# Starting the first routed-expert block before the last shared down-projection, with scratch buffers relocated and PSUM banks for the last chunk rearranged

A Trainium2 kernel in raw Bass, reviewed for correctness before it was run.

## The reference

~~~python
import numpy as np
import jax
import jax.numpy as jnp
def _softmax(x, axis=-1):
    return jax.nn.softmax(x, axis=axis)
def _gelu(x):
    return jax.nn.gelu(x, approximate=True)
def _silu(x):
    return jax.nn.silu(x)
def _sigmoid(x):
    return jax.nn.sigmoid(x)
def _layernorm(x, axis=-1, eps=1e-05):
    m = jnp.mean(x, axis=axis, keepdims=True)
    v = jnp.var(x, axis=axis, keepdims=True)
    return (x - m) / jnp.sqrt(v + eps)
def _scatter_add(tgt, idx, src, axis=0):
    return tgt.at[idx].add(src)
def _segment_sum(src, seg, n):
    return jax.ops.segment_sum(src, seg, n)
kernel_name = 'mk_prb_d1_jaxref_r4_2e98cc'
def setup_inputs(seed: int=0):
    np.random.seed(seed)
    _w = jnp.asarray
    def _L0_attn_setup():
        import jax, jax.numpy as jnp
        import numpy as np
        import math
        DIM_EMB = 256
        KSQRT = math.sqrt(DIM_EMB)
        key = jax.random.key(seed)
        ks = jax.random.split(key, 7)
        b, t, e, d = (4, 1024, DIM_EMB, 256)
        s = 1.0 / math.sqrt(e)
        return {'x': jax.random.normal(ks[0], (b, t, e), dtype=jnp.float32), 'Wq': jax.random.normal(ks[1], (d, e), dtype=jnp.float32) * s, 'bq': jax.random.normal(ks[2], (d,), dtype=jnp.float32) * s, 'Wk': jax.random.normal(ks[3], (d, e), dtype=jnp.float32) * s, 'bk': jax.random.normal(ks[4], (d,), dtype=jnp.float32) * s, 'Wv': jax.random.normal(ks[5], (d, e), dtype=jnp.float32) * s, 'bv': jax.random.normal(ks[6], (d,), dtype=jnp.float32) * s}
    _L0_attn_in = _L0_attn_setup()
    def _L0_ffn_setup():
        import jax, jax.numpy as jnp
        import numpy as np
        DIM = 256
        MOE_HID = 128
        SHARED_HID = 512
        N_EXPERTS = 16
        TOP_K = 2
        NORM_TOPK_PROB = True
        key = jax.random.key(seed)
        ks = jax.random.split(key, 9)
        s = 0.02
        x = jax.random.normal(ks[0], (2, 256, DIM), dtype=jnp.float32)
        Wg = jax.random.normal(ks[1], (N_EXPERTS, DIM), dtype=jnp.float32) * s
        We_gate = jax.random.normal(ks[2], (N_EXPERTS, MOE_HID, DIM), dtype=jnp.float32) * s
        We_up = jax.random.normal(ks[3], (N_EXPERTS, MOE_HID, DIM), dtype=jnp.float32) * s
        We_down = jax.random.normal(ks[4], (N_EXPERTS, DIM, MOE_HID), dtype=jnp.float32) * s
        Ws_gate = jax.random.normal(ks[5], (SHARED_HID, DIM), dtype=jnp.float32) * s
        Ws_up = jax.random.normal(ks[6], (SHARED_HID, DIM), dtype=jnp.float32) * s
        Ws_down = jax.random.normal(ks[7], (DIM, SHARED_HID), dtype=jnp.float32) * s
        Wsg = jax.random.normal(ks[8], (1, DIM), dtype=jnp.float32) * s
        return {'x': x, 'Wg': Wg, 'We_gate': We_gate, 'We_up': We_up, 'We_down': We_down, 'Ws_gate': Ws_gate, 'Ws_up': Ws_up, 'Ws_down': Ws_down, 'Wsg': Wsg}
    _L0_ffn_in = _L0_ffn_setup()
    _d = {'L0_attn_x': _L0_attn_in['x'], 'L0_attn_Wq': _L0_attn_in['Wq'], 'L0_attn_bq': _L0_attn_in['bq'], 'L0_attn_Wk': _L0_attn_in['Wk'], 'L0_attn_bk': _L0_attn_in['bk'], 'L0_attn_Wv': _L0_attn_in['Wv'], 'L0_attn_bv': _L0_attn_in['bv'], 'L0_ffn_Wg': _L0_ffn_in['Wg'], 'L0_ffn_We_gate': _L0_ffn_in['We_gate'], 'L0_ffn_We_up': _L0_ffn_in['We_up'], 'L0_ffn_We_down': _L0_ffn_in['We_down'], 'L0_ffn_Ws_gate': _L0_ffn_in['Ws_gate'], 'L0_ffn_Ws_up': _L0_ffn_in['Ws_up'], 'L0_ffn_Ws_down': _L0_ffn_in['Ws_down'], 'L0_ffn_Wsg': _L0_ffn_in['Wsg']}
    _x0 = _d['L0_attn_x']
    _d['L0_attn_x'] = jax.random.normal(jax.random.fold_in(jax.random.key(seed), 1), (4, 1024, 256), dtype=_x0.dtype)
    del _x0
    return _d
def reference(L0_attn_x, L0_attn_Wq, L0_attn_bq, L0_attn_Wk, L0_attn_bk, L0_attn_Wv, L0_attn_bv, L0_ffn_Wg, L0_ffn_We_gate, L0_ffn_We_up, L0_ffn_We_down, L0_ffn_Ws_gate, L0_ffn_Ws_up, L0_ffn_Ws_down, L0_ffn_Wsg):
    def _L0_attn_ref(x, Wq, bq, Wk, bk, Wv, bv):
        import jax, jax.numpy as jnp
        import numpy as np
        import math
        DIM_EMB = 256
        KSQRT = math.sqrt(DIM_EMB)
        q = jnp.einsum('bte,de->btd', x, Wq) + bq
        k = jnp.einsum('bte,de->btd', x, Wk) + bk
        v = jnp.einsum('bte,de->btd', x, Wv) + bv
        dot = jnp.einsum('bqd,bkd->bqk', q, k) / KSQRT
        p = jax.nn.softmax(dot, axis=-1)
        z = jnp.einsum('bqk,bkd->bqd', p, v)
        return z
    def _L0_ffn_ref(x, Wg, We_gate, We_up, We_down, Ws_gate, Ws_up, Ws_down, Wsg):
        import jax, jax.numpy as jnp
        import numpy as np
        DIM = 256
        MOE_HID = 128
        SHARED_HID = 512
        N_EXPERTS = 16
        TOP_K = 2
        NORM_TOPK_PROB = True
        B, S, D = x.shape
        xt = x.reshape(-1, D)
        gates = jax.nn.softmax(xt @ Wg.T, axis=-1)
        scores, inds = jax.lax.top_k(gates, TOP_K)
        if NORM_TOPK_PROB:
            scores = scores / jnp.sum(scores, axis=-1, keepdims=True)
        g = jnp.einsum('td,ehd->teh', xt, We_gate)
        u = jnp.einsum('td,ehd->teh', xt, We_up)
        h = jax.nn.silu(g) * u
        y_all = jnp.einsum('teh,edh->ted', h, We_down)
        y_sel = jnp.take_along_axis(y_all, inds[:, :, None], axis=1)
        y = jnp.sum(y_sel * scores[:, :, None], axis=1)
        shared = jax.nn.silu(xt @ Ws_gate.T) * (xt @ Ws_up.T) @ Ws_down.T
        y = y + jax.nn.sigmoid(xt @ Wsg.T) * shared
        return y.reshape(B, S, D)
    x = L0_attn_x
    xn = _layernorm(x, axis=-1)
    x = x + _L0_attn_ref(xn, L0_attn_Wq, L0_attn_bq, L0_attn_Wk, L0_attn_bk, L0_attn_Wv, L0_attn_bv) + _L0_ffn_ref(xn, L0_ffn_Wg, L0_ffn_We_gate, L0_ffn_We_up, L0_ffn_We_down, L0_ffn_Ws_gate, L0_ffn_Ws_up, L0_ffn_Ws_down, L0_ffn_Wsg)
    return x
_drawn_inputs = setup_inputs
def setup_inputs(seed=0):
    import zlib
    import numpy as np
    out = dict(_drawn_inputs(seed))
    spreads = {}
    factors = {'L0_attn_bq': 47.474,
     'L0_attn_bk': 64.0,
     'L0_ffn_Wg': 7.174,
     'L0_ffn_We_gate': 6.738,
     'L0_ffn_We_up': 6.659,
     'L0_ffn_We_down': 6.641,
     'L0_ffn_Ws_gate': 4.715,
     'L0_ffn_Ws_up': 4.671,
     'L0_ffn_Ws_down': 4.686,
     'L0_ffn_Wsg': 8.0,
     'L0_attn_Wq': 3.081,
     'L0_attn_Wk': 2.711,
     'L0_attn_bv': 3.711}
    for name, (base, spread) in spreads.items():
        noise = np.random.default_rng([zlib.crc32(name.encode()), seed]).standard_normal(out[name].shape)
        drawn = base * np.exp(spread * noise) if base else spread * noise
        out[name] = jnp.asarray(drawn.astype(out[name].dtype))
    for name, factor in factors.items():
        out[name] = (out[name] * factor).astype(out[name].dtype)
    return out
~~~

## The kernel before

This version passed the check below.

Parts that the change does not touch are left out, as marked.

~~~python
from contextlib import ExitStack
import numpy as np
import concourse.bass as bass
from concourse import mybir
F32 = mybir.dt.float32
F32R = mybir.dt.float32r
BF16 = mybir.dt.bfloat16
F16 = mybir.dt.float16
I32 = mybir.dt.int32
U32 = mybir.dt.uint32
ALU = mybir.AluOpType
ACT = mybir.ActivationFunctionType
X = mybir.AxisListType.X
P = 128
NB, NT, D = 4, 1024, 256
TILES = NB * NT // P
BT = NT // P
KD = D // P
NE, HID = 16, 128
SH = 512
SJ = SH // P
TOPK = 2
CT = 4
CHUNK = CT * P
NCH = TILES // CT
GROUPS = NCH
KT = NT // P
BLOCKS = TOPK * TILES + NE
PAIRS = BLOCKS // 2
RC = NE + 2
RLO = 32
EPS = 1e-5
XR = 4
YR = 3
PR = 3
BANK = 512
MAPPED = 4
MAPS = TILES // MAPPED
MIDDLE = TILES * P // 2
HI, LO = 0, 1
PASSES = ((HI, HI), (HI, LO), (LO, HI))
def shape_constants():
# ... lines 43 to 53 left out
    f = np.concatenate([
        np.eye(P, dtype=np.float32),
        np.tile(np.arange(NE, dtype=np.float32), (P, 1)),
        np.tile((np.arange(NE)[None, :] <= np.arange(NE)[:, None]).reshape(-1).astype(np.float32), (P, 1)),
        np.tile(np.arange(P, dtype=np.float32), (P, 1)),
# ... lines 59 to 62 left out
AWAY = range(2, 6)
QT = TILES // 4
PER = P // NE
ROOTS = ((0,), (1,), (2, 3), (4, 5, 6, 7))
ORDER = (0, 1, 2, 3, 4, 5, 12, 6, 13, 7, 15, 8, 9, 14, 10, 11)
ON_DVE = (5, 7, *range(9, NE))
ON_POOL = tuple(n for n in range(NE) if n not in ON_DVE)
def plan():
# ... lines 71 to 132 left out
        25: ([("slot_sums",), ("slots", 0), ("slots", 1)], [("expert_split", 6)], []),
        26: ([], [("slot_parts",)], []),
        27: ([], [], [("slot_hots", 0), ("slot_hots", 1), ("blocks", 0)]),
        28: ([("expert_split", 7)], [], []),
        30: ([("slot_hots", 2)], [], []),
        31: ([("rows_map", 0), ("rows_map", 1)], [], []),
        32: ([("expert_split", 8)], [("expert_split", 9)], []),
        34: ([], [("slot_hots", 3), ("slot_hots", 4)], []),
        35: ([("rows_map", 2)], [], []),
        36: ([("rows_map", 3), ("slot_hots", 5), ("rows_map", 4), ("slot_hots", 6)], [], []),
        38: ([], [("expert_split", 10)], []),
        39: ([], [("rows_map", 5)], []),
        40: ([("blocks", 1), ("rows_map", 6), ("expert_split", 11)], [], []),
        41: ([], [("slot_hots", 7)], []),
        43: ([("expert_split", 12), ("rows_map", 7), ("rows_known",)], [], []),
        44: ([], [("pair_scores",), ("expert_split", 13)], []),
        45: ([], [("expert_split", 14)], [("expert_split", 15)]),
        47: ([], [], [("row_slots",)]),
    }
    for n, (part, c, m) in enumerate(shared):
        if n + 2 == len(shared):
            steps += [("blk_load", b) for b in range(XR)] + [("blk_turn", 0), ("blk_turn", 1)]
        part(c, m, *beside.get(n, ([], [], [])))
    steps.append(("qkv_load",))
    beside = {5: ("qkv_split", 0), 6: ("qkv_split", 1), 7: ("qkv_split", 2), 9: ("mix", 0), 10: ("mix", 1),
              11: ("mix_bias",), 13: ("keys_load", 0)}
    for b in range(PAIRS + 2):
        if b < PAIRS:
            steps.append(("blk_gate_up", b))
        if 0 < b <= PAIRS:
            steps.append(("blk_hidden", b - 1))
        if b > 1:
            steps.append(("blk_down", b - 2))
        if b + 2 < PAIRS:
            steps.append(("blk_turn", b + 2))
        if b + XR < PAIRS:
            steps.append(("blk_load", b + XR))
        if b in beside:
            steps.append(beside[b])
        if 3 <= b < 3 + TILES:
            steps.append(("bias_in", b - 3))
    def split(kind, b, u):
        return [(kind, b, u), (kind + "_split", b, u)]
    def scores(g, pair):
        return [("scores", g, pair), ("scores_copy", g, pair)]
    def weigh(n):
        return [("weigh", n), ("weigh_sum", n)]
    def rows(i):
        return [("rows_in", i), *([("gather", i + YR)] if i + YR < TILES else [])]
# ... lines 182 to 264 left out
def build(nc, x, bv, Wqkv, bqk_in, Wr, We, Ws, const_f, const_b, out):
# ... lines 266 to 269 left out
    with ctx:
        top = [(nc.sbuf_base + 63) // 64 * 64]
        def region(nbytes):
            at = top[0]
            top[0] += (nbytes + 31) // 32 * 32
# ... lines 275 to 282 left out
        EWC = 3 * D
        PART = 4 * KD * NT
        VC = D + 2
# ... lines 286 to 290 left out
        XTC = 4 * 2 * KD * CHUNK
# ... lines 292 to 302 left out
        xn = [at("xn0", r_xn, [P, CT, D]), at("xn1", place_of(4) + len(AWAY) * XTC, [P, CT, D])]
        logits_sb = at("logits_sb", place_of(12), [P, TILES, RC])
        router = at("router", place_of(11) + 1024, [P, KD, P], F32R)
        logits_t = at("logits_t", place_of(12) + 2560, [P, BANK])
        shift_w = at("shift_w", place_of(11) + 2048, [P, KD, D])
        router_f = at("router_f", place_of(11) + 5120, [P, KD, RC])
        places16 = at("places16", place_of(11) + 5376, [P, P], F16)
        bq_wide = at("bq_wide", place_of(11) + 2048 + 4 * KD * D, [P, KD, P])
        top8 = at("top8", place_of(13), [P, TILES, 8])
        idx8 = at("idx8", place_of(13) + 1024, [P, TILES, 8], U32)
        hot = at("hot", place_of(13) + 2048, [P, 3, TILES, NE], BF16)
        tot_b = at("tot_b", place_of(13) + 5120, [P, TILES * NE // P, P], BF16)
        blk_tmp = at("blk_tmp", place_of(14), [P, BLOCKS, NE])
        cb_before = at("cb_before", place_of(15), [P, TILES * NE // P, TILES * NE], BF16)
        slot_tmp = at("slot_tmp", place_of(15) + 4096, [P, TILES, NE])
        place_hot = at("place_hot", place_of(10), [P, 2, MAPPED * TOPK, P], F16)
        block_hot = at("block_hot", place_of(10) + 2 * 2 * MAPPED * TOPK * P,
                       [P, 2, MAPPED * TOPK, BLOCKS], F16)
        slot_blk16 = at("slot_blk16", place_of(11) + 512, [P, TILES, TOPK], F16)
        blk_x = at("blk_x", r_xn, [P, XR, 2, D])
        blk_xT = at("blk_xT", r_xt, [P, 2, 2, 2 * KD * P], F32R)
        blk_sil = at("blk_sil", r_h, [P, 2, 2, HID])
        blk_h = at("blk_h", r_h + 2048, [P, 2, 2, HID])
        blk_hT = at("blk_hT", r_h + 4096, [P, 2, 2, 2 * P], F32R)
        blk_y = at("blk_y", r_h + 8192, [P, XR, 2, D])
        w_mix, w_v = (at(n, r_w + i * 4 * 2 * KD * D, [P, 2, KD, D], F32R) for i, n in enumerate(("w_mix", "w_v")))
        wqk = at("wqk", r_w + 4 * 4 * KD * D, [P, 2, 2, KD, D], F32R)
        xbT = [[at("xbT_hi", r_w + 4 * 4 * KD * D, [P, KD, NT], F32R),
                at("xbT_lo", r_xt + 4 * 2 * 2 * 2 * KD * P, [P, KD, NT], F32R)],
               [at("xbT_hi1", r_ew + 2 * PART, [P, KD, NT], F32R), at("xbT_lo1", r_ew + 3 * PART, [P, KD, NT], F32R)]]
        r_xr = r_w + 4 * 4 * KD * D + PART
        qT = at("qT", r_ew, [P, 2, KD, NT], F32R)
        vv = at("vv", r_ew + 4 * PART, [P, 2, 2, BT, VC], F32R)
        r_pT = r_ew + 4 * PART + 4 * 2 * 2 * BT * VC
        pT = [*(at(f"pT{n}", r_pT + n * PART, [P, 2, NT], F32R) for n in range(CT - 1)),
              at(f"pT{CT - 1}", r_xr, [P, 2, NT], F32R)]
        scored_t = at("scored_t", r_h, [P, KT, CHUNK])
        top_keys = at("top_keys", r_h + 4 * KT * CHUNK, [P, 2, CHUNK])
        r_late = r_h + 4 * (KT + 2) * CHUNK
        probs_f = [at("probs_f0", r_pT + 3 * PART, [P, KT, P]), at("probs_f1", r_late, [P, KT, P]),
                   at("probs_f2", r_xn + 4 * YR * 2 * D, [P, KT, P])]
        less_wide = at("less_wide", r_pT + 3 * PART + 4 * NT, [P, CT, P])
        rows_y = at("rows_y", r_xn, [P, YR, 2, D])
        cf = own("cf", [P, P + NE + NE * NE + P + TILES])
        ident = cf[:, 0:P]
        iota_e = cf[:, P:P + NE]
        tri_e = cf[:, P + NE:P + NE + NE * NE]
        iota_p = cf[:, P + NE + NE * NE:P + NE + NE * NE + P]
        iota_b = iota_p[:, 0:BLOCKS]
        token = cf[:, P + NE + NE * NE + P:P + NE + NE * NE + P + TILES]
        cb = own("cb", [P, P + 2 + NE], BF16)
        earlier = cb[:, 0:P]
        ones = cb[:, P:P + 1]
        same_e = cb[:, P + 2:P + 2 + NE]
        CB = P + 2 + NE
        sil = own("sil", [P, 2, BANK])
        moments = own("moments", [P, TILES, 2])
        bn_stats_out = own("bn_stats_out", [P, TILES, 6])
        var_q = own("var_q", [P, TILES])
        root_var = own("root_var", [P, TILES])
        root_table = own("root_table", [P, 1])
        quotient = own("quotient", [P, TILES])
        negm = own("negm", [P, TILES])
        std = own("std", [P, TILES])
        rstd = own("rstd", [P, TILES])
        ek = own("ek", [P, TOPK, TILES])
        gap = own("gap", [P, TILES])
        score = own("score", [P, 3, TILES])
        slotf = own("slotf", [P, TOPK, TILES])
        slot = own("slot", [P, TOPK, TILES], U32)
        slot_i = own("slot_i", [P, 2, TOPK, TILES], I32)
        slot_blk = own("slot_blk", [P, TOPK, TILES])
        slot_place = own("slot_place", [P, TILES, TOPK], F16)
        row_f = own("row_f", [P, BLOCKS])
        row = own("row", [P, BLOCKS], U32)
        nblk_i = own("nblk_i", [P, 2, NE], I32)
        nblk = own("nblk", [P, 3, NE])
# ... lines 380 to 392 left out
        ps = ctx.enter_context(nc.psum_tensor("ps", [P, 8, BANK], F32))
        rows = nc.dram_tensor("rows", (TILES * P, D), F32, kind="Internal").ap()
        rows_t = rows.rearrange("(c p n) d -> p c n d", p=P, n=CT)
        keys = nc.dram_tensor("keys", (NCH, P, 2, KD, CHUNK), F32, kind="Internal").ap()
        ytab = nc.dram_tensor("ytab", (BLOCKS * P, D), F32, kind="Internal").ap()
        x_t = x.rearrange("(c p n) d -> p c n d", p=P, n=CT)
        out_t = out.rearrange("(c p n) d -> p c n d", p=P, n=CT)
        SCALE = float(D) ** -0.5
        def sem(name):
            return ctx.enter_context(nc.semaphore(name))
# ... lines 403 to 450 left out
        TURNS = KD * NCH
        ROUTED = {"ek": 2, "gap": 3, "hot": 6, "totals": 7, "summed": 14, "slots": 18, "blocks": 21}
        Y_LAST = 16 * (PAIRS // XR)
        ROWS_LAST = 16 * (NCH // 2)
        LAST_SUMS = range(TILES - CT - 2, TILES - 2)
# ... lines 456 to 463 left out
        def split_waits(e, last):
            for done, made in ((expert_lo_p, ON_POOL), (expert_lo_v, ON_DVE)):
                n = sum(1 for m in made if m <= last)
                if n:
                    e.wait_ge(done, n)
        def xT_of(c):
            return xT_away[c - AWAY[0]] if c in AWAY else xT_room[c % 2]
        def normed(e, c, n, done):
            i = CT * c + n
            e.tensor_scalar(xn[c % 2][:, n, :], acc[:, i, :], moments[:, i, 0:1], rstd[:, i:i + 1],
                            ALU.subtract, ALU.mult).then_inc(done, 1)
        def normed_away(c):
            return 2 if c == 0 else 0
# ... lines 477 to 482 left out
        def sync_program(e):
            def load_x(c):
                e.dma_start(acc[:, CT * c:CT * c + CT, :], x_t[:, c, :, :]).then_inc(x_loaded[c], 16)
            def load_gate_up(j):
                e.dma_start(stage_gu[:, j, :], Ws[:, j * BANK:(j + 1) * BANK]).then_inc(shared_loaded[j], 16)
            def load_expert(n):
                e.dma_start(stage_e[:, n % 2, :], We[ORDER[n]]).then_inc(expert_loaded[n % 2], 16)
# ... lines 490 to 555 left out
        def pool_program(e):
            e.memset(zero[:, :], 0.0).then_inc(zero_made, 1)
            e.memset(router[:, :, :].bitcast(F32), 0.0).then_inc(router_blank, 1)
            for kind, *a in steps:
# ... lines 560 to 589 left out
                elif kind == "gather":
                    i, r = a[0], a[0] % YR
                    if i == 0:
                        e.wait_ge(slot_parted, 10)
                        for s in y_stored:
                            e.wait_ge(s, Y_LAST)
                        e.wait_ge(blk_turned, PAIRS)
                    if i >= YR:
                        e.wait_ge(moe_added, TOPK * (i - YR + 1))
# ... lines 599 to 603 left out
        def tensor_program(e):
            def product(dst, stationary, moving, done, steps=KD):
                n, total = 0, steps * len(PASSES)
                for k in range(steps):
                    for p, q in PASSES:
                        ins = e.matmul(dst, stationary(p, k), moving(q, k), start=(n == 0), stop=(n == total - 1))
                        n += 1
                ins.then_inc(done, 1)
            def turn(dst, srcs, done):
                for n, s in enumerate(srcs):
                    ins = e.transpose(dst[:, n * P:(n + 1) * P], s, ident)
                ins.then_inc(done, 1)
            def turn_bank(who):
                bank, prev = before[who]
# ... lines 618 to 639 left out
            def ring_banks(who):
                r, prev = before[who]
                if prev is None and r == 0:
                    e.wait_ge(blk_xT_lo, PAIRS)
                elif prev is None:
                    e.wait_ge(blk_hidden, PAIRS)
                elif prev[0] == "heads":
                    e.wait_ge(head_lo, 2 * nth[prev])
# ... lines 648 to 655 left out
            for kind, *a in steps:
# ... lines 657 to 664 left out
                elif kind == "row_shift":
# ... lines 666 to 672 left out
                    for k in range(KD):
                        ins = e.matmul(ps[:, bank, 2:3], bq_wide[:, k, :], bqk[:, 1, k:k + 1],
                                       start=(k == 0), stop=(k == KD - 1))
                    ins.then_inc(shift_summed, 1)
                elif kind == "logits":
                    c = a[0]
# ... lines 679 to 682 left out
                    for k in range(KD):
                        for q in (HI, LO):
                            ins = e.matmul(ps[:, bank, :], router[:, k, :], xT_of(c)[:, q, k, :], start=(at == 0),
                                           stop=(at == 2 * KD - 1))
                            at += 1
                    ins.then_inc(summed_t, 1)
                elif kind == "logits_turn":
                    c = a[0]
                    e.wait_ge(logits_t_copied, c + 1)
                    bank = turn_bank(("logits_turn", c))
                    for n in range(CT):
                        ins = e.transpose(ps[:, bank, n * P:(n + 1) * P], logits_t[:, n * P:(n + 1) * P], ident)
                    ins.then_inc(logits_made, 1)
                elif kind == "gate_up":
                    c, j = a
                    at = SJ * c + j
                    bg, bu = 2 + 2 * (at % 2), 3 + 2 * (at % 2)
                    if j == 0:
                        e.wait_ge(xT_lo, KD * (c + 1))
                    if c == 0:
                        e.wait_ge(shared_lo, j + 1)
                    if at >= 2:
                        e.wait_ge(hidden, at - 1)
                    product(ps[:, bg, :], lambda p, k: shared_w[:, p, j * BANK + k * P:j * BANK + (k + 1) * P],
                            lambda q, k: xT_of(c)[:, q, k, :], gate)
                    product(ps[:, bu, :], lambda p, k: shared_w[:, p, j * BANK + (KD + k) * P:j * BANK + (KD + k + 1) * P],
                            lambda q, k: xT_of(c)[:, q, k, :], up)
                elif kind == "down":
                    c, m = a
                    b, prev = 6 + m, before[("down", c, m)][1]
                    if (c, m) == (0, 0):
                        e.wait_ge(shift_made, 2)
                        e.wait_ge(shared_lo, 6)
                    if prev is not None:
                        e.wait_ge(shared_added, 2 * nth[prev])
                    for n in (2 * m, 2 * m + 1):
                        at, total = 0, SJ * len(PASSES)
                        for j in range(SJ):
                            if n == 0:
                                e.wait_ge(hT_lo, SJ * c + j + 1)
                            for p, q in PASSES:
                                ins = e.matmul(ps[:, b, (n % 2) * D:(n % 2 + 1) * D], hT[:, p, j, n * P:(n + 1) * P],
                                               shared_w[:, q, 2 * KD * SH + j * D:2 * KD * SH + (j + 1) * D],
                                               start=(at == 0), stop=(at == total - 1))
                                at += 1
                        ins.then_inc(downed, 1)
                elif kind == "counts":
                    bank = turn_bank(("counts",))
                    e.wait_ge(const_b_loaded, 32)
                    e.wait_ge(routed, ROUTED["hot"])
                    for n in range(TILES // PER):
                        ins = e.matmul(ps[:, bank, n:n + 1], hot[:, 2, n * PER:(n + 1) * PER, :], ones, start=True,
                                       stop=True)
                    ins.then_inc(routed_pe, 1)
                elif kind == "ranks":
                    bank = turn_bank(("ranks", 0))
# ... lines 739 to 744 left out
                    for n in range(TILES // PER):
                        ins = e.matmul(ps[:, bank, 0:NE], tot_b[:, n, :], same_e, start=(n == 0),
                                       stop=(n == TILES // PER - 1))
                    ins.then_inc(routed_pe, 1)
                elif kind == "rows_map":
                    g = a[0]
# ... lines 751 to 753 left out
                    for n in range(MAPPED * TOPK):
                        ins = e.matmul(ps[:, bank, 0:BLOCKS], place_hot[:, g % 2, n, :], block_hot[:, g % 2, n, :],
                                       start=(n == 0), stop=(n == MAPPED * TOPK - 1))
                    ins.then_inc(rows_mapped, 1)
                elif kind == "blk_turn":
                    b, q = a[0], a[0] % XR
                    e.wait_ge(blk_loaded[q], 16 * 2 * (b // XR + 1))
                    bank = turn_bank(("blk_turn", b))
                    turn(ps[:, bank, :], [blk_x[:, q, n, k * P:(k + 1) * P] for n in range(2) for k in range(KD)],
                         blk_turned)
                elif kind == "blk_gate_up":
                    b, r = a[0], a[0] % 2
                    if b == 0:
                        e.wait_ge(routed, ROUTED["blocks"])
                        split_waits(e, NE - 1)
                        e.wait_ge(hidden, SJ * NCH)
                    if b % 2 == 0:
                        _, values = nc.values_load_multi_w_load_instructions(
# ... lines 772 to 778 left out
                    for n in range(2):
                        at, total = 0, KD * len(PASSES)
                        for k in range(KD):
                            for p, q in PASSES:
# ... lines 783 to 786 left out
                                at += 1
                        ins.then_inc(blk_gu, 1)
                elif kind == "blk_hidden":
                    b, r = a[0], a[0] % 2
# ... lines 791 to 794 left out
                elif kind == "blk_down":
                    b, r = a[0], a[0] % 2
                    e.wait_ge(blk_hT_lo, b + 1)
                    if b < 2:
                        e.wait_ge(shared_added, 4 * NCH)
                    else:
                        e.wait_ge(y_copied_a if b % 2 else y_copied_v, b // 2)
                    for n in range(2):
                        for at, (p, q) in enumerate(PASSES):
                            ins = e.matmul(ps[:, 6 + r, n * D:(n + 1) * D], blk_hT[:, r, p, n * P:(n + 1) * P],
                                           weights(b, n, q, 2 * D, D), start=(at == 0), stop=(at == len(PASSES) - 1))
                        ins.then_inc(blk_downed, 1)
                elif kind == "mix":
                    m = a[0]
# ... lines 809 to 811 left out
                elif kind == "mix_bias":
                    bank = turn_bank(("mix_bias",))
                    for m in range(KD):
                        for k in range(KD):
                            ins = e.matmul(ps[:, bank, m:m + 1], stage_qkv[1][:, k * D + m * P:k * D + (m + 1) * P],
                                           bqk[:, 0, k:k + 1], start=(k == 0), stop=(k == KD - 1))
                    ins.then_inc(bias_mixed, 1)
                elif kind == "heads":
                    b, u = a
# ... lines 821 to 863 left out
                elif kind == "weigh":
# ... lines 865 to 876 left out
                    elif n > LAST_SUMS[-1]:
                        e.wait_ge(z_added, n - len(LAST_SUMS) - 1)
                    else:
                        e.wait_ge(z_added, n - 1)
                    product(ps[:, sum_bank(n), 0:VC], lambda p, k: pT[n % CT][:, p, k * P:(k + 1) * P],
                            lambda q, k: vv[:, b % 2, q, k, :], weighed, steps=BT)
        def scalar_program(e):
            def copied(hi, src, done):
                e.activation(hi, src, ACT.Copy).then_inc(done, 1)
            e.dma_start(ident, const_f[:, 0:P]).then_inc(ident_loaded, 16)
            e.dma_start(router_f[:, :, :], Wr).then_inc(router_loaded, 16)
# ... lines 888 to 890 left out
            for kind, *a in steps:
# ... lines 892 to 926 left out
                elif kind == "best_experts":
                    q = a[0]
                    qs = slice(q * QT, (q + 1) * QT)
                    e.wait_ge(logits_added, 2 * (q + 1))
                    e.activation(score[:, 2, qs], logits_sb[:, qs, NE], ACT.Tanh, scale=0.5).then_inc(tanh_made, 1)
                elif kind == "tokens_in":
                    c = a[0]
                    for k in range(KD):
                        e.wait_ge(turned, KD * c + k + 1)
                        if c > AWAY[-1] and k == 0:
                            e.wait_ge(up, SJ * (c % 2 + 1))
                            e.wait_ge(keys_stored[c % 2], 16)
                        copied(xT_of(c)[:, HI, k, :], ps[:, before[("tokens_in", c, k)][0], :], xT_hi)
                elif kind == "weights_hi":
                    n = a[0]
                    e.wait_ge(shared_loaded[min(n, SJ)], 16)
                    copied(shared_w[:, HI, n * BANK:(n + 1) * BANK], staged(n), shared_hi)
                elif kind == "silu":
# ... lines 945 to 947 left out
                    if at >= 2:
                        e.wait_ge(hT_lo, at - 1)
                    e.activation(sil[:, at % 2, :], ps[:, 2 + 2 * (at % 2), :], ACT.Silu).then_inc(silu, 1)
                elif kind == "hidden":
                    c, j = a
                    at = SJ * c + j
                    e.wait_ge(hidden, at + 1)
                    if j == 0 and c > 0:
                        e.wait_ge(downed, 4 * c)
                    copied(hT[:, HI, j, :], sil[:, at % 2, :], hT_hi)
                elif kind == "expert_split":
# ... lines 959 to 961 left out
                    if expert in (4, 5, 6, 8):
                        done = {4: 2, 5: 3, 6: 4, 8: 5}[expert]
                        e.wait_ge(up, SJ * (done + 1))
                        e.wait_ge(keys_stored[done], 16)
                    elif expert == 9:
                        e.wait_ge(turned, TURNS)
# ... lines 968 to 981 left out
                        e.wait_ge(const_f_loaded, 16)
                    e.wait_ge(block_hot_found, g + 1)
                    for n in range(MAPPED):
                        i = MAPPED * g + n
                        these = block_hot[:, g % 2, TOPK * n:TOPK * (n + 1), :]
                        e.activation(these, these, ACT.Copy, scale=token[:, i:i + 1]).then_inc(block_hot_made, 1)
                elif kind == "pair_scores":
                    e.wait_ge(routed, ROUTED["gap"])
                    e.activation(score[:, 0, :], gap[:, :], ACT.Tanh, scale=0.5).then_inc(tanh_made, 1)
                elif kind == "blk_turn":
                    b, r = a[0], a[0] % 2
                    e.wait_ge(blk_turned, b + 1)
                    if b < 2:
                        e.wait_ge(up, SJ * NCH)
                    else:
                        e.wait_ge(blk_gu, 2 * (b - 1))
                    copied(blk_xT[:, r, HI, :], ps[:, r, :], blk_xT_hi)
                elif kind == "blk_gate_up":
                    b, r = a[0], a[0] % 2
                    e.wait_ge(blk_gu, 2 * (b + 1))
                    if b == 0:
                        e.wait_ge(downed, 4 * NCH)
                    if b >= 2:
                        e.wait_ge(blk_hidden, b - 1)
                    gu = ps[:, 2 + r, :].rearrange("p (n c) -> p n c", n=2)
                    e.activation(blk_sil[:, r, :, :], gu[:, :, 0:HID], ACT.Silu).then_inc(blk_silu, 1)
                elif kind == "blk_hidden":
                    b, r = a[0], a[0] % 2
                    e.wait_ge(blk_h_turned, b + 1)
                    if b >= 2:
                        e.wait_ge(blk_downed, 2 * (b - 1))
                    copied(blk_hT[:, r, HI, :], ps[:, 4 + r, 0:2 * P], blk_hT_hi)
                elif kind == "blk_down" and a[0] % 2:
                    b, y = a[0], a[0] % XR
                    e.wait_ge(blk_downed, 2 * (b + 1))
                    if b >= XR:
                        e.wait_ge(y_stored[y], 16 * (b // XR))
                    e.activation(blk_y[:, y, :, :], ps[:, 6 + b % 2, :].rearrange("p (n c) -> p n c", n=2),
                                 ACT.Copy).then_inc(y_copied_a, 1)
                elif kind == "qkv_split":
                    n = a[0]
                    e.wait_ge(qkv_loaded[n], 16)
                    hi = (w_v[:, HI, :, :] if n == 2 else wqk[:, HI, n, :, :]).rearrange("p k d -> p (k d)")
# ... lines 1025 to 1032 left out
                elif kind == "heads_split":
                    b, u = a
                    b0 = 2 * before[("heads", b, u)][0]
                    if (b, u) == (0, 0):
                        e.wait_ge(blk_downed, 2 * PAIRS)
                        e.wait_ge(bias_made, 1)
                    for m in range(2):
# ... lines 1040 to 1073 left out
        def vector_program(e):
            def remainder(lo, src, hi, done):
                e.tensor_tensor(lo, src, hi.bitcast(F32), ALU.subtract).then_inc(done, 1)
            for kind, *a in steps:
                if kind == "stats":
                    c = a[0]
                    for i in range(CT * c, CT * c + CT):
                        if i == 0:
                            e.wait_ge(x_loaded_half, 16)
                        elif i == CT * c + (CT // 2 if c == 0 else 0):
                            e.wait_ge(x_loaded[c], 16)
                        e.bn_stats(bn_stats_out[:, i, :], acc[:, i, :]).then_inc(stats, 1)
                    e.wait_ge(stats, CT * (c + 1))
                    for i in range(CT * c, CT * c + CT):
                        e.bn_aggr(moments[:, i, :], bn_stats_out[:, i, :]).then_inc(moments_made, 1)
                elif kind == "root":
                    ts = chunks_of(a)
                    e.wait_ge(moments_made, CT * (a[-1] + 1))
                    e.tensor_scalar(var_q[:, ts], moments[:, ts, 1], EPS, 0.25, ALU.add, ALU.mult).then_inc(var_made, 1)
                elif kind == "invert":
                    ts = chunks_of(a)
# ... lines 1095 to 1097 left out
                    e.wait_ge(inverted, 5 * n - 4)
                    e.tensor_tensor(quotient[:, ts], quotient[:, ts], var_q[:, ts], ALU.mult).then_inc(inverted, 1)
                    e.wait_ge(inverted, 5 * n - 3)
                    e.tensor_tensor(std[:, ts], quotient[:, ts], root_var[:, ts], ALU.add).then_inc(inverted, 1)
# ... lines 1102 to 1104 left out
                    e.scalar_tensor_tensor(out=negm[:, ts], in0=moments[:, ts, 0], scalar=-1.0, in1=rstd[:, ts],
                                           op0=ALU.mult, op1=ALU.mult).then_inc(inverted, 1)
                elif kind == "norm" and a[0] == 0:
                    e.wait_ge(inverted, inverse_of(0))
# ... lines 1109 to 1120 left out
                elif kind == "best_experts":
# ... lines 1122 to 1129 left out
                    e.wait_ge(tanh_made, q + 1)
                    e.tensor_scalar(score[:, 2, qs], score[:, 2, qs], 0.5, 0.5, ALU.mult, ALU.add).then_inc(scored, 1)
                    e.wait_ge(shift_made, 2)
                    e.tensor_scalar(shift[:, qs], logits_sb[:, qs, RC - 1], bqbk[:, 0:1], None, ALU.add).then_inc(shifted, 1)
# ... lines 1134 to 1138 left out
                                  xT_lo)
                elif kind == "weights_lo":
                    n = a[0]
                    cols = slice(n * BANK, (n + 1) * BANK)
                    e.wait_ge(shared_hi, n + 1)
                    remainder(shared_w[:, LO, cols], staged(n), shared_w[:, HI, cols], shared_lo)
                elif kind == "silu":
                    c, j = a
                    at = SJ * c + j
                    r = at % 2
                    e.wait_ge(silu, at + 1)
                    e.wait_ge(up, at + 1)
                    e.tensor_tensor(sil[:, r, :], sil[:, r, :], ps[:, 3 + 2 * r, :], ALU.mult).then_inc(hidden, 1)
                elif kind == "hidden":
                    c, j = a
                    at = SJ * c + j
                    e.wait_ge(hT_hi, at + 1)
                    remainder(hT[:, LO, j, :], sil[:, at % 2, :], hT[:, HI, j, :], hT_lo)
                elif kind == "shared_sum":
                    c, m = a
                    b = 6 + m
                    e.wait_ge(downed, 4 * c + 2 * m + 2)
                    for n in (2 * m, 2 * m + 1):
                        i = CT * c + n
                        if n == 0:
                            e.wait_ge(scored, i // QT + 1)
                        e.scalar_tensor_tensor(out=acc[:, i, :], in0=ps[:, b, (n % 2) * D:(n % 2 + 1) * D],
                                               scalar=score[:, 2, i:i + 1], in1=acc[:, i, :], op0=ALU.mult,
                                               op1=ALU.add).then_inc(shared_added, 1)
                elif kind == "expert_split" and a[0] in ON_DVE:
                    n = a[0]
                    e.wait_ge(expert_hi, n + 1)
                    remainder(expert_w[:, ORDER[n], LO, :], stage_e[:, n % 2, :], expert_w[:, ORDER[n], HI, :], expert_lo_v)
                elif kind == "choices":
                    e.wait_ge(top_index, TILES)
                    for k in range(TOPK):
                        e.tensor_copy(ek[:, k, :], idx8[:, :, k]).then_inc(routed, 1)
                    e.tensor_tensor(gap[:, :], top8[:, :, 0], top8[:, :, 1], ALU.subtract).then_inc(routed, 1)
                elif kind == "hot":
                    k = a[0]
                    if k == 0:
                        e.wait_ge(const_f_loaded, 16)
                        e.wait_ge(routed, ROUTED["ek"])
                    e.tensor_tensor(hot[:, k, :, :], iota_e.unsqueeze(1).to_broadcast([P, TILES, NE]),
                                    ek[:, k, :].unsqueeze(2).to_broadcast([P, TILES, NE]), ALU.is_equal).then_inc(routed, 1)
                    if k == TOPK - 1:
                        e.wait_ge(routed, ROUTED["hot"] - 1)
                        e.tensor_tensor(hot[:, 2, :, :], hot[:, 0, :, :], hot[:, 1, :, :], ALU.add).then_inc(routed, 1)
                elif kind == "counts":
# ... lines 1188 to 1190 left out
                elif kind == "slot_sums":
# ... lines 1192 to 1200 left out
                    e.tensor_tensor(slot_tmp[:, 0:NE, :], tri_e.rearrange("p (a b) -> p a b", b=NE),
                                    nblk[:, 0, :].unsqueeze(1).to_broadcast([P, NE, NE]), ALU.mult).then_inc(routed, 1)
                    e.wait_ge(routed, at + 4)
                    e.tensor_reduce(nblk[:, 1, :], slot_tmp[:, 0:NE, :], X, ALU.add).then_inc(routed, 1)
# ... lines 1205 to 1211 left out
                elif kind == "slots":
                    at, k = ROUTED["summed"] + 2 * a[0], a[0]
                    blk2 = blk_tmp[:, 0:TILES, :]
                    e.wait_ge(routed, at)
                    e.tensor_tensor(blk2, slot_tmp[:, :, :], hot[:, k, :, :], ALU.mult).then_inc(routed, 1)
                    e.wait_ge(routed, at + 1)
                    e.tensor_reduce(slotf[:, k, :], blk2, X, ALU.add).then_inc(routed, 1)
# ... lines 1219 to 1232 left out
                elif kind == "row_slots":
# ... lines 1234 to 1236 left out
                    e.scalar_tensor_tensor(out=slotf[:, :, :], in0=slot_i[:, 1, :, :], scalar=2.0 * P - 2.0,
                                           in1=slot_blk[:, :, :], op0=ALU.mult, op1=ALU.add).then_inc(slot_parted, 1)
                    e.wait_ge(slot_parted, 8)
                    e.scalar_tensor_tensor(out=slotf[:, :, :], in0=slot_place[:, :, :].rearrange("p i k -> p k i"),
                                           scalar=2.0, in1=slotf[:, :, :], op0=ALU.mult, op1=ALU.add).then_inc(slot_parted, 1)
                    e.wait_ge(slot_parted, 9)
                    e.tensor_copy(slot[:, :, :], slotf[:, :, :]).then_inc(slot_parted, 1)
# ... lines 1244 to 1280 left out
                elif kind == "pair_scores":
                    e.wait_ge(tanh_made, 5)
                    e.tensor_scalar(score[:, 1, :], score[:, 0, :], -0.5, 0.5, ALU.mult, ALU.add).then_inc(scored, 1)
                    e.wait_ge(scored, 5)
                    e.tensor_scalar(score[:, 0, :], score[:, 0, :], 0.5, 0.5, ALU.mult, ALU.add).then_inc(scored, 1)
                elif kind == "blk_turn":
                    b, r = a[0], a[0] % 2
# ... lines 1288 to 1420 left out
def kernel(**inputs):
# ... lines 1422 to 1434 left out
    for name, a in given.items():
        arrays[f"in_{name}"] = a
        args.append(nc.dram_tensor(f"in_{name}", a.shape, mybir.dt.from_np(a.dtype), kind="ExternalInput").ap())
    args.append(nc.dram_tensor("out_0", (NB * NT, D), F32, kind="ExternalOutput").ap())
# ... lines 1439 to 1442 left out
~~~

## The change

The change fills the hand-over from the shared FFN to the routed experts by issuing `("blk_turn", 1)` and `("blk_gate_up", 0)` before the final shared part. `blk_sil` and `blk_h` move from the `hT` region onto `sil`, so the first expert activation waits only for the last `hT_lo` and not for all of `downed`. In the last chunk each token tile gets its own PSUM bank, `6 + n % 2`. The first three `j` slices of both tiles then run ahead of the last slice, and the vector engine can evacuate one tile while the other finishes.

~~~diff
--- before.py
+++ after.py
@@ -150,15 +150,17 @@
         47: ([], [], [("row_slots",)]),
     }
     for n, (part, c, m) in enumerate(shared):
         if n + 2 == len(shared):
-            steps += [("blk_load", b) for b in range(XR)] + [("blk_turn", 0), ("blk_turn", 1)]
+            steps += [("blk_load", b) for b in range(XR)] + [("blk_turn", 0)]
+        if n + 1 == len(shared):
+            steps += [("blk_turn", 1), ("blk_gate_up", 0)]
         part(c, m, *beside.get(n, ([], [], [])))
     steps.append(("qkv_load",))
     beside = {5: ("qkv_split", 0), 6: ("qkv_split", 1), 7: ("qkv_split", 2), 9: ("mix", 0), 10: ("mix", 1),
               11: ("mix_bias",), 13: ("keys_load", 0)}
     for b in range(PAIRS + 2):
-        if b < PAIRS:
+        if 0 < b < PAIRS:
             steps.append(("blk_gate_up", b))
         if 0 < b <= PAIRS:
             steps.append(("blk_hidden", b - 1))
         if b > 1:
@@ -320,10 +322,12 @@
                        [P, 2, MAPPED * TOPK, BLOCKS], F16)
         slot_blk16 = at("slot_blk16", place_of(11) + 512, [P, TILES, TOPK], F16)
         blk_x = at("blk_x", r_xn, [P, XR, 2, D])
         blk_xT = at("blk_xT", r_xt, [P, 2, 2, 2 * KD * P], F32R)
-        blk_sil = at("blk_sil", r_h, [P, 2, 2, HID])
-        blk_h = at("blk_h", r_h + 2048, [P, 2, 2, HID])
+        r_sil = region(4 * 2 * BANK)
+        sil = at("sil", r_sil, [P, 2, BANK])
+        blk_sil = at("blk_sil", r_sil, [P, 2, 2, HID])
+        blk_h = at("blk_h", r_sil + 2048, [P, 2, 2, HID])
         blk_hT = at("blk_hT", r_h + 4096, [P, 2, 2, 2 * P], F32R)
         blk_y = at("blk_y", r_h + 8192, [P, XR, 2, D])
         w_mix, w_v = (at(n, r_w + i * 4 * 2 * KD * D, [P, 2, KD, D], F32R) for i, n in enumerate(("w_mix", "w_v")))
         wqk = at("wqk", r_w + 4 * 4 * KD * D, [P, 2, 2, KD, D], F32R)
@@ -354,9 +358,8 @@
         earlier = cb[:, 0:P]
         ones = cb[:, P:P + 1]
         same_e = cb[:, P + 2:P + 2 + NE]
         CB = P + 2 + NE
-        sil = own("sil", [P, 2, BANK])
         moments = own("moments", [P, TILES, 2])
         bn_stats_out = own("bn_stats_out", [P, TILES, 6])
         var_q = own("var_q", [P, TILES])
         root_var = own("root_var", [P, TILES])
@@ -712,8 +715,24 @@
                     b, prev = 6 + m, before[("down", c, m)][1]
                     if (c, m) == (0, 0):
                         e.wait_ge(shift_made, 2)
                         e.wait_ge(shared_lo, 6)
+                    if c == NCH - 1:
+                        for n in (2 * m, 2 * m + 1):
+                            e.wait_ge(shared_added, 4 * c + (n - 2 if m else 0))
+                        for js in (range(SJ - 1), (SJ - 1,)):
+                            for n in (2 * m, 2 * m + 1):
+                                for j in js:
+                                    e.wait_ge(hT_lo, SJ * c + j + 1)
+                                    for p, q in PASSES:
+                                        ins = e.matmul(
+                                            ps[:, 6 + n % 2, 0:D], hT[:, p, j, n * P:(n + 1) * P],
+                                            shared_w[:, q, 2 * KD * SH + j * D:2 * KD * SH + (j + 1) * D],
+                                            start=(j == 0 and (p, q) == PASSES[0]),
+                                            stop=(j == SJ - 1 and (p, q) == PASSES[-1]))
+                                if js[-1] == SJ - 1:
+                                    ins.then_inc(downed, 1)
+                        continue
                     if prev is not None:
                         e.wait_ge(shared_added, 2 * nth[prev])
                     for n in (2 * m, 2 * m + 1):
                         at, total = 0, SJ * len(PASSES)
@@ -999,9 +1018,9 @@
                 elif kind == "blk_gate_up":
                     b, r = a[0], a[0] % 2
                     e.wait_ge(blk_gu, 2 * (b + 1))
                     if b == 0:
-                        e.wait_ge(downed, 4 * NCH)
+                        e.wait_ge(hT_lo, SJ * NCH)
                     if b >= 2:
                         e.wait_ge(blk_hidden, b - 1)
                     gu = ps[:, 2 + r, :].rearrange("p (n c) -> p n c", n=2)
                     e.activation(blk_sil[:, r, :, :], gu[:, :, 0:HID], ACT.Silu).then_inc(blk_silu, 1)
@@ -1156,15 +1175,19 @@
                     remainder(hT[:, LO, j, :], sil[:, at % 2, :], hT[:, HI, j, :], hT_lo)
                 elif kind == "shared_sum":
                     c, m = a
                     b = 6 + m
-                    e.wait_ge(downed, 4 * c + 2 * m + 2)
+                    if c < NCH - 1:
+                        e.wait_ge(downed, 4 * c + 2 * m + 2)
                     for n in (2 * m, 2 * m + 1):
                         i = CT * c + n
+                        done = ps[:, b, (n % 2) * D:(n % 2 + 1) * D]
+                        if c == NCH - 1:
+                            e.wait_ge(downed, 4 * c + n + 1)
+                            done = ps[:, 6 + n % 2, 0:D]
                         if n == 0:
                             e.wait_ge(scored, i // QT + 1)
-                        e.scalar_tensor_tensor(out=acc[:, i, :], in0=ps[:, b, (n % 2) * D:(n % 2 + 1) * D],
-                                               scalar=score[:, 2, i:i + 1], in1=acc[:, i, :], op0=ALU.mult,
+                        e.scalar_tensor_tensor(out=acc[:, i, :], in0=done, scalar=score[:, 2, i:i + 1], in1=acc[:, i, :], op0=ALU.mult,
                                                op1=ALU.add).then_inc(shared_added, 1)
                 elif kind == "expert_split" and a[0] in ON_DVE:
                     n = a[0]
                     e.wait_ge(expert_hi, n + 1)
~~~

## The check

The check is the build for the chip, then a run in the instruction-level simulator with its race detector on. The run must end, and the outputs must be finite and agree with the reference within bounds. The ways it can end:

A. it passes
B. a data race: two accesses to the same memory (SBUF, PSUM or DRAM) that nothing orders, a PSUM bank conflict among them
C. a semaphore race: a wait that different increments can meet, or an increment or clear that is not ordered with a wait and can change what the wait sees
D. deadlock or hang: instructions wait on each other for ever, whether the build finds the cycle, the simulator stops, or the run times out
E. NaN or inf turns up in an output or on the way
F. wrong values: finite, but they differ from the reference by more than the check allows
G. a read of memory that was never written or still holds another tile's data, or an access out of bounds
H. the build refuses the kernel: no space, an operand or instruction that the hardware rules do not allow, or a check of the builder such as low-precision accumulation
I. the chip stops the program with an error

## The review, before the run

**PSUM banks 6 and 7, last chunk (highest risk).** With c = 7, PE writes tile n into `ps[:, 6 + n % 2, 0:D]`. So n=0 and n=2 share bank 6, and n=1 and n=3 share bank 7, on the same columns. DVE reads each tile in `shared_sum` and then increments `shared_added` once. The counts are 28 after chunks 0..6, 29 after n=0, 30 after n=1, 31 after n=2 and 32 after n=3.

Reusing bank 6 for n=2 needs `shared_added >= 29`. Reusing bank 7 for n=3 needs `>= 30`.

The guard is `e.wait_ge(shared_added, 4 * c + (n - 2 if m else 0))`. For m=1 it yields 28 for n=2 and 29 for n=3. Both waits stand ahead of all matmuls, so PE holds 29 in total. That covers bank 6 but not bank 7. The `start` matmul of n=3 may overwrite bank 7 while DVE still reads n=1 from it.

Could something else order them? PE issues these steps between `down(7,0)` and `down(7,1)`:
- `blk_turn 1` waits for `blk_loaded` and the earlier user of its turn bank. That user is evacuated before part 46.
- `blk_gate_up 0` waits for `routed` 21, the expert splits (issued by part 45) and `hidden` 32. Its elided lines presumably wait for `blk_xT_lo` 1. On DVE all of these precede `shared_sum(7,0)`, because `blk_turn 0` is placed ahead of part 46.
- The `hT_lo` waits stop at 32, which `down(7,0)` already required.

None of these implies that n=1 was read. The twelve expert matmuls and nine n=2 matmuls make a real overlap unlikely, so values would probably be right. Time is not an ordering, though. The Trainium skill's PSUM page makes a PE write against a VectorE read in one bank and quadrant a collision.

**m=0 of the last chunk.** It waits for 28, so all of chunk 6 has left both banks. Safe.

**`downed`.** There is one increment per tile, on the j=3 pass. DVE waits for `4 * c + n + 1`, which is 29 to 32. The counts match.

**Accumulation flags.** The interleaved groups lie in different banks, with one `start` and one `stop` each. Safe.

**`sil` / `blk_sil` / `blk_h`.** `sil` is 4096 bytes: `blk_sil` covers the first 2048 and `blk_h` the second. ACT waits for `hT_lo` 32, after every reader of `sil`. DVE writes `blk_h` after `blk_silu`, which inherits that wait. Safe.

**`blk_hT` and `blk_y` still lie over `hT`.** ACT no longer waits for `downed` 32 directly. It writes `blk_hT` after `blk_h_turned`, whose transposes PE issues after `down(7,1)`. PE completes in order, so the `hT` reads are finished. `blk_y` follows `blk_downed`, which is later still.

**`shared_w` region reused by the `qkv_split` outputs.** Those ACT writes come at b=5, 6 and 7, after `blk_h_turned` increments that follow `down(7,1)`. Safe.

**Banks 2 to 5.** `e.wait_ge(hidden, SJ * NCH)` still guards PE before the first expert matmul. `blk_down` for b<2 waits for `shared_added` 32, so it is safe in banks 6 and 7.

**Turn banks.** `blk_turn` 0 and 1 stay adjacent among the turns, and the banks keep matching `ps[:, r, :]`.

**Deadlock.** PE waits at `down(7,1)` for DVE's `shared_sum(7,0)`, which precedes DVE's `blk_gate_up 0`. ACT's `blk_gate_up 0` needs `blk_gu` 2, issued before `down(7,1)`. There is no cycle.

**Build and numerics.** Region size is unchanged, slices fit one bank, and the three-pass product keeps its terms.

**Least trusted:** the `shared_added` threshold for n=3. It should be 30, that is `n - 1`.

Chances: A 9%, B 83%, C 2%, D 2%, E 0.5%, F 2%, G 0.5%, H 0.5%, I 0.5%.

Forecast: B.

## The result

The version failed with a data race.

~~~text
PsumBankConflict: PSUM bank conflict (core 0): PE WRITE(ps) and the earlier DVE READ(ps) both use PSUM bank 7, partitions 0-31, and nothing orders them: the earlier instruction is DVE instruction #351 and engine PE is only synchronized with DVE instructions through #350. Two engines may not access one 2048-byte PSUM bank within the same 32-partition quadrant at the same time, reads included and whether or not their bytes overlap (here partitions 0-127 on DVE and 0-127 on PE): the bank is one single-ported RAM per partition and the hardware does not arbitrate. On trn2 the NEFF runs to completion and NRT reports TRAINIUM_NC_ERROR_TYPE_PSUM_COLLISION (NRT_EXEC_COMPLETED_WITH_ERR, code 1004), a colliding read can return corrupted data and a colliding Activation or DVE write is mostly dropped; measured for every pairing of a PE write, an Activation read or write and a DVE read or write in one block, clean across quadrants and across banks. Order the two with a semaphore wait, or put them on different banks. (neuron-cc's scheduler fences such pairs, in a pass concourse does not run; Tile serializes the accesses to each PSUM bank.)
Prior Instruction I-2719 : DVE TensorScalarPtr wait:S[downed]>=30 out=[dt.float32@acc_49_set+7424:[[8192, 128], [1, 256]]] in=[dt.float32@ps_set+3584:[[4096, 128], [1, 256]], dt.float32@score_121_set+93:[[96, 128], [1, 1]], dt.float32@acc_49_set+7424:[[8192, 128], [1, 256]]] op0=AluOpType.mult reverse0=False op1=AluOpType.add reverse1=False apply_transpose=False is_tensor_scalar_addr=False is_scalar_tensor_tensor=True is_tensor_tensor_scan=False negate_second_output=False  update:S[shared_added]++1
Current Instruction I-5065 :  PE Matmult wait:S[hT_lo]>=29 out=[dt.float32@ps_set+3584:[[4096, 128], [1, 256]]] in=[dt.float32r@shared_w_51_set+2048:[[6144, 128], [1, 256]], dt.float32r@hT_52_set+384:[[4096, 128], [1, 128]]] start_tensor_calc=True stop_tensor_calc=False tile_size=(128, 128) tile_position=(0, 0) 
~~~

## The repair

A later version passed the same check. Against the failing version:

~~~diff
--- before.py
+++ after.py
@@ -712,19 +712,19 @@
                             lambda q, k: xT_of(c)[:, q, k, :], up)
                 elif kind == "down":
                     c, m = a
                     b, prev = 6 + m, before[("down", c, m)][1]
                     if (c, m) == (0, 0):
                         e.wait_ge(shift_made, 2)
                         e.wait_ge(shared_lo, 6)
                     if c == NCH - 1:
                         for n in (2 * m, 2 * m + 1):
-                            e.wait_ge(shared_added, 4 * c + (n - 2 if m else 0))
+                            e.wait_ge(shared_added, 4 * c + (n - 1 if m else 0))
                         for js in (range(SJ - 1), (SJ - 1,)):
                             for n in (2 * m, 2 * m + 1):
                                 for j in js:
                                     e.wait_ge(hT_lo, SJ * c + j + 1)
                                     for p, q in PASSES:
                                         ins = e.matmul(
                                             ps[:, 6 + n % 2, 0:D], hT[:, p, j, n * P:(n + 1) * P],
                                             shared_w[:, q, 2 * KD * SH + j * D:2 * KD * SH + (j + 1) * D],
                                             start=(j == 0 and (p, q) == PASSES[0]),
~~~

## Why

**The lines.** In the last chunk the tensor engine takes its bank from the parity of the tile, `ps[:, 6 + n % 2, 0:D]`. Tiles 0 and 2 share bank 6, and tiles 1 and 3 share bank 7, on the same columns. The guard against reuse is `e.wait_ge(shared_added, 4 * c + (n - 2 if m else 0))`.

**The counts.** With c = 7, `shared_added` stands at 28 once chunks 0 to 6 are drained. Each `shared_sum` instruction of chunk 7 adds one: 29 means tile 0 has been read, 30 means tile 1.
- Tile 2 overwrites tile 0's bank and needs 29; the line asks for 28 + 0 = 28.
- Tile 3 overwrites tile 1's bank and needs 30; the line asks for 28 + 1 = 29.

Both thresholds are one too low, because "tile n - 2 has been read" is a count of n - 1. Both waits stand in one loop ahead of every matmul of the step, so PE reaches 29 before it writes anything. That covers bank 6 by accident. Bank 7 is left open.

**The message.** The DVE operand `ps_set+3584` is 7 × 512, the first column of bank 7. Its `acc` offset 7424 is 29 × 256, so i = 29 = 4 × 7 + 1, which is tile 1. Its `S[downed]>=30` is `4 * c + n + 1` with n = 1. The score offset 93 is 2 × 32 + 29, the same tile.

The PE instruction writes the same `ps_set+3584`. Its `hT` offset 384 is 3 × 128, and it waits for `S[hT_lo]>=29`, so it is tile 3, j = 0. It has `start_tensor_calc=True`, which makes it the first matmul of that tile.

PE is synchronized with DVE through #350, and the unordered read is #351. This fits a wait for 29 that is met by tile 0's increment, one instruction before tile 1's. The expert work issued earlier evidently brought PE no later knowledge of DVE.

**How the change created it.** The old code put both tiles of an m into one bank, `6 + m`, on different columns, and waited for that bank's previous user with `2 * nth[prev]`. Under the new layout the previous user of the bank is, for m = 1, in the same chunk, and the new branch leaves by `continue` before the old wait.

**The repair.** It changes one line, to `n - 1 if m else 0`. Tile 2 now asks for 29 and tile 3 for 30. The increment for 30 is attached to tile 1's reading instruction, so PE cannot write bank 7 before that read completes. This is a real ordering and not a silenced check. The later version passed with this as its only difference.

The m = 0 arm still asks for 28 for both tiles, which is right: both banks are then free of chunk 6.

**Lines with no part in the fault.** The repair leaves these alone, and the check passes with them:
- the move of `sil`, `blk_sil` and `blk_h`;
- the moved `blk_turn` and the earlier `blk_gate_up`;
- the `hT_lo` wait on ScalarE;
- the per-tile `downed` waits.

**Not settled.** The run does not show whether the failing version would also have given wrong values. Moving the 30 wait down to tile 3's first matmul could let tile 2 start sooner; that is not run.

## On a chip

Harm is possible: the Trainium skill's PSUM page reports that a matmul write meeting a VectorE read in one bank and quadrant raises an error, returned when the run has ended, and mostly gives the reader wrong data; the tool message names the same error and says that a colliding read can return corrupted data. Whether the two would overlap here depends on timing, since nine matmuls of tile 2 stand between the wait and the write to bank 7. No chip run is shown.

## The review in hindsight

The review was right in cause, place and letter. The deciding step was to write down what each value of `shared_added` means for chunk 7 (29 after tile 0, 30 after tile 1), then put n = 2 and n = 3 into the guard. It also saw that both waits precede all matmuls, so "PE holds 29 in total". That separates the covered bank 6 from the open bank 7.

It then looked for any other wait between the two `down` steps that would carry PE past tile 1's read, and found none. The message's "only synchronized with DVE instructions through #350" bears that out. It also named the corrected expression, `n - 1`, which is the repair.

Some of its supports rest on left-out lines: the placing of the expert steps between `down(7,0)` and `down(7,1)`, the turn-bank wait, and the wait it calls presumable. The message shows that none of these brought PE past DVE instruction #350. Its remark that values would probably be right is an estimate that no run shows.

## What to carry to other kernels

When a change lets tiles share a PSUM bank in a new rotation, write for each reuse the tile that last held the bank and the semaphore count after that tile's read. Where each tile's read adds one, in tile order from tile 0, "tile k has been read" is a count of k + 1, so a guard written with the tile's index is one short. If several waits on one semaphore that is only incremented stand together ahead of the work, the largest decides, and it can cover one bank while leaving another open. Intervening matmuls that would probably take long enough are not an ordering.
